# Attention front end re-paced: masked-query copies merged on GpSimd, the low-part split of Q and K spread over two steps, and layer-norm of x issued one step sooner

A Trainium2 kernel in raw Bass, reviewed for correctness before it was run.

## The reference

~~~python
import numpy as np
import jax
import jax.numpy as jnp
def _softmax(x, axis=-1):
    return jax.nn.softmax(x, axis=axis)
def _gelu(x):
    return jax.nn.gelu(x, approximate=True)
def _silu(x):
    return jax.nn.silu(x)
def _sigmoid(x):
    return jax.nn.sigmoid(x)
def _layernorm(x, axis=-1, eps=1e-05):
    m = jnp.mean(x, axis=axis, keepdims=True)
    v = jnp.var(x, axis=axis, keepdims=True)
    return (x - m) / jnp.sqrt(v + eps)
def _scatter_add(tgt, idx, src, axis=0):
    return tgt.at[idx].add(src)
def _segment_sum(src, seg, n):
    return jax.ops.segment_sum(src, seg, n)
kernel_name = 'mk_xattn_ffn_d1_seqx_r8_f58787'
def setup_inputs(seed: int=0):
    np.random.seed(seed)
    _w = jnp.asarray
    def _rec_inputs():
        import jax
        import jax.numpy as jnp
        _rk = jax.random.key(seed)
        x = -0.0002928 + 1 * jax.random.normal(jax.random.fold_in(_rk, 1), (64, 64, 128), jnp.float32)
        _lenS = 64 - jax.random.randint(jax.random.fold_in(_rk, 7), (64,), 0, max(1, 64 // 4) + 1, jnp.int32)
        _lenS2 = 64 - jax.random.randint(jax.random.fold_in(_rk, 8), (64,), 0, max(1, 64 // 4) + 1, jnp.int32)
        _ctx_1024P = jax.random.normal(jax.random.fold_in(_rk, 11), (64, 16, 128), jnp.float32)
        _ctx_1024c = jax.random.dirichlet(jax.random.fold_in(_rk, 511), 0.3 * jnp.ones((16,), jnp.float32), (64, 64))
        _ctx_1024t = jnp.einsum('bsk,bkd->bsd', _ctx_1024c, _ctx_1024P)
        _ctx_1024t = _ctx_1024t * jax.lax.rsqrt(jnp.mean(jnp.square(_ctx_1024t)) + 1e-12) * 0.953939
        ctx_1024 = -1.39393e-06 + 0.999914 * (_ctx_1024t + 0.3 * jax.random.normal(jax.random.fold_in(_rk, 611), (64, 64, 128), jnp.float32))
        _validS = jnp.arange(64)[None, :] < _lenS[:, None]
        _validS2 = jnp.arange(64)[None, :] < _lenS2[:, None]
        _causal = jnp.tril(jnp.ones((64, 64), dtype=bool))
        mask_Bx16xSxS2_ff0 = jnp.where(jnp.ones((64, 16, 64, 64), dtype=bool), 0.0, -1000000000.0).astype(jnp.float32)
        return (x, ctx_1024, mask_Bx16xSxS2_ff0)
    x, ctx_1024, mask_Bx16xSxS2_ff0 = _rec_inputs()
    def _L0_xattn_setup():
        import jax, jax.numpy as jnp
        import numpy as np
        B, S, D = (2, 256, 128)
        H = 16
        DH = D // H
        LAMBDA_INIT = 0.8
        EPS = 1e-05
        SCALE = 1.0 / np.sqrt(DH)
        key = jax.random.key(seed)
        ks = jax.random.split(key, 13)
        inp = {'query': jax.random.normal(ks[0], (B, S, D), jnp.float32), 'key': jax.random.normal(ks[1], (B, S, D), jnp.float32), 'value': jax.random.normal(ks[2], (B, S, D), jnp.float32), 'attn_mask': jnp.zeros((B, H, S, S), jnp.float32), 'W_q': jax.random.normal(ks[3], (D, 2 * DH * H), jnp.float32) * 0.02, 'W_k': jax.random.normal(ks[4], (D, 2 * DH * H), jnp.float32) * 0.02, 'W_v': jax.random.normal(ks[5], (D, DH * H), jnp.float32) * 0.02, 'W_o': jax.random.normal(ks[6], (DH * H, D), jnp.float32) * 0.02, 'lambda_q1': jax.random.normal(ks[7], (H, DH), jnp.float32) * 0.1, 'lambda_k1': jax.random.normal(ks[8], (H, DH), jnp.float32) * 0.1, 'lambda_q2': jax.random.normal(ks[9], (H, DH), jnp.float32) * 0.1, 'lambda_k2': jax.random.normal(ks[10], (H, DH), jnp.float32) * 0.1, 'rms_scale': jnp.ones((DH,), jnp.float32)}
        return inp
    _L0_xattn_all = _L0_xattn_setup()
    _L0_xattn_in = {k: v for k, v in _L0_xattn_all.items() if k in ('W_q', 'W_k', 'W_v', 'W_o', 'lambda_q1', 'lambda_k1', 'lambda_q2', 'lambda_k2', 'rms_scale')}
    del _L0_xattn_all
    def _L0_ffn_setup():
        import jax, jax.numpy as jnp
        import numpy as np
        DMODEL = 128
        N_EXPERTS = 32
        EXPERT_SIZE = 64
        N_HEADS = 4
        WEIGHT_SCALE = 1.0
        key = jax.random.key(seed)
        k0, k1, k2, k3 = jax.random.split(key, 4)
        x = jax.random.normal(k0, (2, 256, DMODEL), dtype=jnp.float32)
        expert_sel = jax.random.normal(k1, (N_EXPERTS, DMODEL), dtype=jnp.float32) * DMODEL ** (-0.5)
        keys = jax.random.normal(k2, (N_EXPERTS, DMODEL, EXPERT_SIZE), dtype=jnp.float32) * DMODEL ** (-0.5)
        values = jax.random.normal(k3, (N_EXPERTS, EXPERT_SIZE, DMODEL), dtype=jnp.float32) * (N_EXPERTS * EXPERT_SIZE) ** (-0.5)
        return {'x': x, 'expert_sel': expert_sel, 'keys': keys, 'values': values}
    _L0_ffn_all = _L0_ffn_setup()
    _L0_ffn_in = {k: v for k, v in _L0_ffn_all.items() if k in ('expert_sel', 'keys', 'values')}
    del _L0_ffn_all
    return {'x': x, 'ctx_1024': ctx_1024, 'mask_Bx16xSxS2_ff0': mask_Bx16xSxS2_ff0, 'L0_xattn_W_q': _L0_xattn_in['W_q'], 'L0_xattn_W_k': _L0_xattn_in['W_k'], 'L0_xattn_W_v': _L0_xattn_in['W_v'], 'L0_xattn_W_o': _L0_xattn_in['W_o'], 'L0_xattn_lambda_q1': _L0_xattn_in['lambda_q1'], 'L0_xattn_lambda_k1': _L0_xattn_in['lambda_k1'], 'L0_xattn_lambda_q2': _L0_xattn_in['lambda_q2'], 'L0_xattn_lambda_k2': _L0_xattn_in['lambda_k2'], 'L0_xattn_rms_scale': _L0_xattn_in['rms_scale'], 'L0_ffn_expert_sel': _L0_ffn_in['expert_sel'], 'L0_ffn_keys': _L0_ffn_in['keys'], 'L0_ffn_values': _L0_ffn_in['values']}
def reference(x, ctx_1024, mask_Bx16xSxS2_ff0, L0_xattn_W_q, L0_xattn_W_k, L0_xattn_W_v, L0_xattn_W_o, L0_xattn_lambda_q1, L0_xattn_lambda_k1, L0_xattn_lambda_q2, L0_xattn_lambda_k2, L0_xattn_rms_scale, L0_ffn_expert_sel, L0_ffn_keys, L0_ffn_values):
    import jax
    import jax.numpy as jnp
    def _L0_xattn_ref(query, key, value, attn_mask, W_q, W_k, W_v, W_o, lambda_q1, lambda_k1, lambda_q2, lambda_k2, rms_scale):
        import jax, jax.numpy as jnp
        import numpy as np
        B, S, D = (2, 256, 128)
        H = 16
        DH = D // H
        LAMBDA_INIT = 0.8
        EPS = 1e-05
        SCALE = 1.0 / np.sqrt(DH)
        b, s, _ = value.shape
        q = (query @ W_q).reshape(b, s, H, 2 * DH).transpose(0, 2, 1, 3)
        k = (key @ W_k).reshape(b, s, H, 2 * DH).transpose(0, 2, 1, 3)
        v = (value @ W_v).reshape(b, s, H, DH).transpose(0, 2, 1, 3)
        q1, q2 = (q[..., :DH], q[..., DH:])
        k1, k2 = (k[..., :DH], k[..., DH:])
        lam = jnp.exp(jnp.sum(lambda_q1 * lambda_k1, -1)) - jnp.exp(jnp.sum(lambda_q2 * lambda_k2, -1)) + LAMBDA_INIT
        lam = lam[None, :, None, None]
        s1 = jnp.einsum('bhqd,bhkd->bhqk', q1, k1) * SCALE + attn_mask
        s2 = jnp.einsum('bhqd,bhkd->bhqk', q2, k2) * SCALE + attn_mask
        attn = jax.nn.softmax(s1, axis=-1) - lam * jax.nn.softmax(s2, axis=-1)
        out = jnp.einsum('bhqk,bhkd->bhqd', attn, v)
        rms = jnp.sqrt(jnp.mean(out * out, axis=-1, keepdims=True) + EPS)
        out = out / rms * rms_scale
        out = out * (1.0 - LAMBDA_INIT)
        out = out.transpose(0, 2, 1, 3).reshape(b, s, H * DH)
        return out @ W_o
    def _L0_ffn_ref(x, expert_sel, keys, values):
        import jax, jax.numpy as jnp
        import numpy as np
        DMODEL = 128
        N_EXPERTS = 32
        EXPERT_SIZE = 64
        N_HEADS = 4
        WEIGHT_SCALE = 1.0
        B, S, D = x.shape
        xt = x.reshape(-1, D)
        N = xt.shape[0]
        sel_logits = jnp.einsum('nd,ed->ne', xt, expert_sel)
        gates = jax.nn.sigmoid(sel_logits)
        sel_val, sel_idx = jax.lax.top_k(gates, N_HEADS)
        gate_full = jnp.zeros_like(gates).at[jnp.arange(N)[:, None], sel_idx].set(sel_val)
        scores = jax.nn.relu(jnp.einsum('nd,edf->nef', xt, keys))
        scores = scores * gate_full[:, :, None]
        out = jnp.einsum('nef,efv->nv', scores, values)
        return out.reshape(B, S, -1)
    x = x + _L0_xattn_ref(_layernorm(x, axis=-1), ctx_1024, ctx_1024, mask_Bx16xSxS2_ff0, L0_xattn_W_q, L0_xattn_W_k, L0_xattn_W_v, L0_xattn_W_o, L0_xattn_lambda_q1, L0_xattn_lambda_k1, L0_xattn_lambda_q2, L0_xattn_lambda_k2, L0_xattn_rms_scale)
    x = x + _L0_ffn_ref(_layernorm(x, axis=-1), L0_ffn_expert_sel, L0_ffn_keys, L0_ffn_values)
    return x
_drawn_inputs = setup_inputs
def setup_inputs(seed=0):
    import zlib
    import numpy as np
    out = dict(_drawn_inputs(seed))
    spreads = {'L0_xattn_rms_scale': (1.0, 0.6)}
    factors = {'L0_xattn_W_q': 3.433,
     'L0_xattn_W_k': 3.575,
     'L0_xattn_lambda_q1': 8.0,
     'L0_xattn_lambda_k1': 8.0,
     'L0_xattn_lambda_q2': 8.0,
     'L0_xattn_lambda_k2': 8.0}
    for name, (base, spread) in spreads.items():
        noise = np.random.default_rng([zlib.crc32(name.encode()), seed]).standard_normal(out[name].shape)
        drawn = base * np.exp(spread * noise) if base else spread * noise
        out[name] = jnp.asarray(drawn.astype(out[name].dtype))
    for name, factor in factors.items():
        out[name] = (out[name] * factor).astype(out[name].dtype)
    return out
~~~

## The kernel before

This version passed the check below.

Parts that the change does not touch are left out, as marked.

~~~python
from contextlib import ExitStack
import concourse.bass as bass
from concourse import mybir
ALU = mybir.AluOpType
ACT = mybir.ActivationFunctionType
AX = mybir.AxisListType
F32 = mybir.dt.float32
F16 = mybir.dt.float16
BF16 = mybir.dt.bfloat16
I32 = mybir.dt.int32
P = 128
B, S, D = 64, 64, 128
H, DH = 16, 8
E, F, TOPK = 32, 64, 4
LAMBDA_INIT = 0.8
EPS = 1e-5
QK_SCALE = DH ** -0.5
NT = B * S // P
NG = 4
NU = NT * NG
HP = H // 2
NC = 8
TC = NT // NC
CW = TC * P
FT = E * F // P
EPT = P // F
KW, VW = E * F, FT * D
PIECE = 640
OW = 2 * HP * 2 * 9
RSQRT_MAGIC = float(0x5F3759DF)
HIDE = -3.0e38
NOMATCH = 3.0e38
DOWN_LAG = 4
SHIFT_LAG = 2
EXP_LAG = 3
LOW_LAG = 4
TURN_LAG = 6
COPY_LAG = 7
PV_LAG = 8
OUT_LAG = 9
TB = 4
NB = NT // TB
def some(v):
    return not isinstance(v, int) or v > 0
def unit(i, e, g, lag):
    back, g2 = divmod(g - lag, NG)
    return i + back, (e + back) % TB, g2
def tile(i, e, ahead):
    return i + ahead, (e + ahead) % TB
def has(c, ahead):
# ... lines 51 to 53 left out
def xattn_ffn(nc, x, ctx_in, mask, W_q, W_k, W_v, W_o, lq1, lk1, lq2, lk2, rms_scale,
              expert_sel, keys, values, out):
    with ExitStack() as stack:
        def sb(name, shape, dt=F32):
            return stack.enter_context(nc.sbuf_tensor(name, shape, dt))
        def sem(name):
            return stack.enter_context(nc.semaphore(name))
# ... lines 61 to 142 left out
        bank = [stack.enter_context(nc.psum_tensor(f"bank{r}", [P, 512], F32)) for r in range(8)]
# ... lines 144 to 228 left out
        N_W = 16 * 3
        N_LAM = 16 * 4
        N_EW = 16 * 2
        N_WP = 16 * (2 * 2 * HP)
        block = stack.enter_context(nc.Block())
        @block.sync
        def _(sp):
# ... lines 236 to 259 left out
            for a in range(4):
                src = (lq1, lk1, lq2, lk2)[a].rearrange("(o h) d -> o (h d)", o=1)
                sp.dma_start(lam_in[:, a, :], src.to_broadcast([P, H * DH])).then_inc(lam_in_s, 16)
            sp.dma_start(ew[:, 0:KW].rearrange("d (e f) -> d e f", e=E),
                         keys.rearrange("e d f -> d e f")).then_inc(ew_in, 16)
# ... lines 265 to 272 left out
            for b in range(2):
                for hp in range(HP):
                    r0 = (HP * b + hp) * DH
                    src = W_o.rearrange("(hp j d) n -> hp d j n", j=2, d=DH)[hp]
                    sp.dma_start(wo_raw[r0:r0 + DH, :, :], src).then_inc(wp_in, 16)
                    sp.dma_start(rms_col[r0:r0 + DH, :],
                                 rms_scale.rearrange("(d o) -> d o", o=1)).then_inc(wp_in, 16)
                next_loads(NT - TB + b, b)
            for e in range(2, TB):
                next_loads(NT - TB + e, e)
        @block.gpsimd
        def _(pool):
            nc.gpsimd.memset(ident[:, :], 0.0).then_inc(ident0, 1)
            pool.wait_ge(ident0, 1)
            nc.gpsimd.affine_select(out=ident[:, :], in_=ident[:, :], compare_op=ALU.not_equal, fill=1.0,
                                    base=0, pattern=[[-1, P]], channel_multiplier=1).then_inc(ident_ok, 1)
            for e in range(TB):
                nc.gpsimd.memset(v_lo[e][:, :, :, :, :], 0.0).then_inc(v_init, 1)
                nc.gpsimd.memset(v_hi[e][:, :, :, :, :], 0.0).then_inc(v_init, 1)
            pool.wait_ge(v_init, 2 * TB)
            for e in range(TB):
                for b in range(2):
                    r = slice(64 * b, 64 * b + 64)
                    nc.gpsimd.memset(v_hi[e][r, :, :, b, 8:9].rearrange("p n j v -> p (n j) v"), 1.0).then_inc(v_init, 1)
            def weights_low(t, cols):
                pool.wait_ge(ew_hi_ok, t)
                nc.gpsimd.tensor_tensor(ew_lo[:, cols], ew[:, cols], ew_hi[:, cols], ALU.subtract).then_inc(ew_lo_ok, 1)
            pool.wait_ge(heads_ok, 1)
            def one_head(i, e, part, h):
                if not real(i):
                    return
                q, qm = ((q_hi, qm_hi), (q_lo, qm_lo))[part]
                pool.wait_ge((qk_hi, qk_lo)[part], 2 * i + 1)
                if some(i - 1):
                    pool.wait_ge(scored, NG * (i - 1))
                kept = head_cols[:, :].unsqueeze(1).unsqueeze(3).to_broadcast([P, 2, NG, S])
                src = q[e % 2][:, h * P:(h + 1) * P].rearrange("p (n s) -> p n s", n=2).unsqueeze(2)
                nc.gpsimd.tensor_tensor(qm[e % 2][:, 2 * h:2 * h + 2, :, :], src.to_broadcast([P, 2, NG, S]), kept,
                                        ALU.mult).then_inc(qm_ready, 1)
            def low_part(i, e, g):
                if not real(i):
                    return
                n = NG * i + g
                pool.wait_ge(high, n + 1)
                if some(n - 3):
                    pool.wait_ge(turned, n - 3)
                nc.gpsimd.tensor_tensor(p_lo[g][:, :, :].rearrange("p a k -> p (a k)"),
                                        prob[4 * (e % 2) + g][:, :, :, :].rearrange("p a b k -> p (a b k)"),
                                        p_hi[g][:, :, :].rearrange("p a k -> p (a k)"),
                                        ALU.subtract).then_inc(low, 1)
            def heads(c, part):
                os_c = os_all[:, bass.ts(c, TC), :].rearrange("p i (n v) -> p (i n) v", v=9)
                if part == 0:
                    pool.wait_ge(inv_done, c + 1)
                    if some(c):
                        pool.wait_ge(on_done, c)
                    nc.gpsimd.tensor_tensor(om[:, :, :, :].rearrange("p n h v -> p (n h) v"), os_c[:, :, 0:8],
                                            linv[:, :, :].rearrange("p n h -> p (n h)").unsqueeze(2).to_broadcast([P, P, 8]),
                                            ALU.mult).then_inc(pool_own, 1)
                if part == 1:
                    pool.wait_ge(pool_own, 2 * c + 1)
                    nc.gpsimd.tensor_tensor(oc[:, :, :], om[:, :, 0, :], om[:, :, 1, :], ALU.subtract).then_inc(pool_own, 1)
                if part == 2:
                    pool.wait_ge(pool_own, 2 * c + 2)
                    nc.gpsimd.tensor_tensor(osq[:, :, :], oc[:, :, :], oc[:, :, :], ALU.mult).then_inc(sq_done, 1)
            def scale_heads(c):
                pool.wait_ge(rr_done, c + 1)
                if some(c):
                    pool.wait_ge(otr_done, c)
                nc.gpsimd.tensor_tensor(on[:, :, :], oc[:, :, :],
                                        sq_y[:, 0:64].unsqueeze(2).to_broadcast([P, 64, 8]),
                                        ALU.mult).then_inc(on_done, 1)
            def low_hidden(c, f):
                n = FT * c + f
                pool.wait_ge(gh_high, n + 1)
                if some(n - 7):
                    pool.wait_ge(used, n - 7)
                nc.gpsimd.tensor_tensor(gh_lo[f % 8][:, :], ghid[f % 4][:, :], gh_hi[f % 8][:, :],
                                        ALU.subtract).then_inc(gh_low, 1)
            def chunk(c):
                for f in range(FT):
                    low_hidden(c, f)
                    if f == 6 and has(c, 2):
                        scale_heads(c + 2)
                    if f in (11, 13, 14) and has(c, 3):
                        heads(c + 3, (11, 13, 14).index(f))
            def head_start(k):
                for c, first in enumerate((2, 8, 21)):
                    if first <= k < first + 3:
                        heads(c, k - first)
                if k == 7:
                    scale_heads(0)
                if k == 20:
                    scale_heads(1)
            def tile_steps(i, e, last=False):
                for g in range(NG):
                    if g == 2:
                        one_head(*tile(i, e, 1), 0, 1)
                    low_part(*unit(i, e, g, LOW_LAG))
                    if g == 1:
                        one_head(*tile(i, e, 1), 0, 0)
                    if g == 2:
                        one_head(*tile(i, e, 1), 1, 0)
                    if g == 3:
                        one_head(*tile(i, e, 1), 1, 1)
                    if last:
                        head_start(i * NG + g - (NT - TB) * NG)
            for part in range(2):
                for h in range(2):
                    one_head(0, 0, part, h)
            for e in range(TB):
                tile_steps(e, e)
            with pool.Fori(1, NB - 1) as t:
                for e in range(TB):
                    tile_steps(TB * t + e, e)
                    if e == 0:
                        weights_low(t, bass.ts(t - 1, PIECE))
            weights_low(NB - 1, slice(PIECE * (NB - 2), KW + VW))
            for e in range(TB + 3):
                tile_steps(NT - TB + e, e % TB, True)
            pool.wait_ge(turned, NU)
            chunk(0)
            with pool.Fori(0, NC // 2 - 2) as u:
                chunk(2 * u + 1)
                chunk(2 * u + 2)
            for c in range(NC - 3, NC):
                chunk(c)
        @block.tensor
        def _(pe):
# ... lines 402 to 413 left out
            def project_waits(i):
# ... lines 415 to 417 left out
                if some(i):
                    pe.wait_ge(qk_lo, 2 * i)
            def project_v(i, e):
                if not real(i):
                    return
                pe.matmul(m_ps[:, 2 * P:3 * P], xc_t[e % 2][:, 1, :], wv[:, :], start=True,
                          stop=True, skip_group_check=True).then_inc(vp_done, 1)
            def project_qk(i, e):
                if not real(i):
                    return
                for h in range(2):
                    pe.matmul(m2_ps[:, h * P:(h + 1) * P], wq[:, h, :], xc_t[e % 2][:, 0, :], start=(h == 0), stop=True,
                              skip_group_check=True)
                for h in range(2):
                    mm = pe.matmul(m2_ps[:, (2 + h) * P:(3 + h) * P], wk[:, h, :], xc_t[e % 2][:, 1, :],
                                   start=False, stop=True, skip_group_check=True)
                mm.then_inc(qk_done, 1)
            def scores(i, e, g):
                if not real(i):
                    return
                n = NG * i + g
                if g == 0:
                    pe.wait_ge(qm_ready, 4 * i + 4)
                    pe.wait_ge(qk_lo, 2 * i + 2)
                if some(n - 1):
                    pe.wait_ge(masked, n - 1)
                rows = slice(32 * g, 32 * g + 32)
                for p in range(2):
                    for h in range(2):
                        for b in range(2):
                            o = ((p * 2 + h) * 2 + b) * S
                            for a, (ql, kl) in enumerate(((qm_hi, k_hi), (qm_hi, k_lo), (qm_lo, k_hi))):
                                mm = pe.matmul(sc_ps[g % 2][:, o:o + S],
                                               ql[e % 2][rows, 2 * h + b, 2 * p:2 * p + 2, :].rearrange("p j s -> p (j s)"),
                                               kl[e % 2][rows, h, b * S:b * S + S],
                                               start=(o == 0 and a == 0), stop=(a == 2), skip_group_check=True)
                mm.then_inc(scored, 1)
            def turn(i, e, g):
                if not real(i):
                    return
                n = NG * i + g
# ... lines 459 to 461 left out
                pt = pt_ps[g % 2][:, :].bitcast(F16)
                for part, src in enumerate((p_hi, p_lo)):
                    for a in range(4):
                        o = (4 * part + a) * P
                        mm = pe.transpose(pt[:, o:o + P], src[g][:, a, :], ident_h[:, :])
                mm.then_inc(turned, 1)
            def attend(i, e, g):
# ... lines 469 to 478 left out
                for p in range(2):
                    for h in range(2):
                        o = (((g % 2) * 2 + p) * 2 + h) * 36
                        for a, (part, v) in enumerate(((0, v_hi), (0, v_lo), (1, v_hi))):
                            mm = pe.matmul(o_ps[g // 2][:, o:o + 36], p_t[g % 2][:, part, 2 * p + h, :],
                                           v[e][:, 2 * g + p, :, :, :].rearrange("p j b v -> p (j b v)"),
                                           start=(g % 2 == 0 and o == 0 and a == 0), stop=(a == 2),
# ... lines 486 to 582 left out
            def head_start(k):
                if k == 10:
                    pe.wait_ge(qk_lo, 2 * NT)
                    turn_heads(0)
                if k == 12:
# ... lines 588 to 601 left out
            def tile_steps(i, e, turns, last=False):
                for g in range(NG):
                    scores(i, e, g)
                    turn(*unit(i, e, g, TURN_LAG))
                    if g == 1:
                        pre_turn_waits(*tile(i, e, 2), turns + (e + 2) // TB + 1)
                    if g == 2:
                        project_waits(i + 2)
                    attend(*unit(i, e, g, PV_LAG))
                    if g == 1:
                        pre_turn(*tile(i, e, 2))
                    if g == 2:
                        project_v(*tile(i, e, 2))
                    if g == 3:
                        project_qk(*tile(i, e, 2))
                    if last:
                        head_start(i * NG + g - (NT - TB) * NG)
# ... lines 619 to 657 left out
        def _(act):
            act.wait_ge(ident_ok, 1)
            for a in range(3):
                r = slice(32 * a, 32 * a + 32)
                nc.scalar.copy(spread[r, :].rearrange("p (e f) -> p e f", e=E),
                               ident[r, r].unsqueeze(2).to_broadcast([E, E, F])).then_inc(spread_ok, 1)
            act.wait_ge(w_in, N_W)
            for raw, w in ((wq_raw, wq), (wk_raw, wk)):
                for h in range(2):
                    src = raw[:, :].rearrange("p (n a d) -> p n a d", n=H, a=2)[:, :, h, :]
                    nc.scalar.copy(w[:, h, :].rearrange("p (n d) -> p n d", n=H), src).then_inc(w_perm, 1)
            def pre_turn_out(i, e):
                if not real(i):
                    return
                act.wait_ge(tr_done, i + 1)
                if some(i - 1):
                    act.wait_ge(qk_done, i - 1)
                    act.wait_ge(vp_done, i - 1)
                nc.scalar.copy(xc_t[e % 2][:, :, :].rearrange("p a t -> p (a t)"), m_ps[:, 0:2 * P]).then_inc(xt_ready, 1)
            def qk_high(i, e):
                if not real(i):
                    return
                act.wait_ge(qk_done, i + 1)
                if some(i - 1):
                    act.wait_ge(qm_ready, 4 * (i - 1))
                    act.wait_ge(scored, NG * (i - 1))
                    act.wait_ge(qk_lo, 2 * (i - 1))
                nc.scalar.mul(q_hi[e % 2][:, :], m2_ps[:, 0:2 * P], QK_SCALE).then_inc(qk_hi, 1)
                nc.scalar.copy(k_hi[e % 2][:, :, :].rearrange("p h t -> p (h t)"), m2_ps[:, 2 * P:4 * P]).then_inc(qk_hi, 1)
            def v_high(i, e):
                if not real(i):
                    return
                act.wait_ge(vp_done, i + 1)
                if some(i - 3):
                    act.wait_ge(pv_done, NG * (i - 3))
                elif i == 0:
                    act.wait_ge(v_init, 4 * TB)
                for b in range(2):
                    r = slice(64 * b, 64 * b + 64)
                    nc.scalar.copy(v_hi[e][r, :, :, b, 0:8].rearrange("p n j v -> p (n j) v"),
                                   m_ps[r, 2 * P:3 * P].rearrange("p (n v) -> p n v", v=DH)).then_inc(v_hi_out, 1)
            def exponent(i, e, g):
                if not real(i):
# ... lines 701 to 723 left out
            def sums_out(i, e, g):
# ... lines 725 to 727 left out
                act.wait_ge(pv_done, NG * i + g + 1)
                src = o_ps[m][0:64, 0:288].rearrange("p (n v) -> p n v", v=36)[:, :, 0:18]
                dst = os_all[0:64, bass.ds(i, 1), :].rearrange("p i (b n v) -> p (i n) b v", b=2, v=9)
                nc.scalar.copy(dst[:, 8 * m:8 * m + 8, :, :], src.rearrange("p n (b v) -> p n b v", b=2)).then_inc(o_out_a, 1)
            def weights_high(cols):
                nc.scalar.copy(ew_hi[:, cols], ew[:, cols]).then_inc(ew_hi_ok, 1)
# ... lines 734 to 743 left out
            def logits_out(c):
                act.wait_ge(lg_done, c + 1)
                if some(c):
                    act.wait_ge(parts_done, c)
                src = t_ps[:, 0:TC * E]
                nc.scalar.activation(sig[:, :, :].rearrange("p i e -> p (i e)"), src, ACT.Exp, scale=-1.0).then_inc(lg_out, 1)
                nc.scalar.copy(logit[:, :, :].rearrange("p i e -> p (i e)"), src).then_inc(lg_out, 1)
            def gates_out(c, r):
                act.wait_ge(gtr_done, c + 1)
# ... lines 753 to 858 left out
        def _(dve):
# ... lines 860 to 869 left out
            class Chain(Own):
                SEQ = 37
# ... lines 872 to 879 left out
            dve.wait_ge(ident_ok, 1)
            nc.vector.tensor_reduce(head_cols[:, :], ident[:, :].rearrange("p (g j d) -> p j g d", g=NG, j=NG),
                                    AX.XY, ALU.add).then_inc(heads_ok, 1)
            nc.vector.tensor_copy(ident_h[:, :], ident[:, :]).then_inc(consts_ok, 1)
            def root_estimate(ch, v, y):
                ch(nc.vector.tensor_scalar(y.bitcast(I32), v.bitcast(I32), -0.5, RSQRT_MAGIC, ALU.mult, ALU.add))
            def newton(ch, v, y, w, done=None):
                ch(nc.vector.tensor_tensor(w, y, y, ALU.mult))
                ch(nc.vector.scalar_tensor_tensor(out=w, in0=w, scalar=-0.5, in1=v, op0=ALU.mult, op1=ALU.mult))
                ins = nc.vector.scalar_tensor_tensor(out=y, in0=w, scalar=1.5, in1=y, op0=ALU.add, op1=ALU.mult)
                if done:
                    ins.then_inc(done, 1)
                else:
                    ch(ins)
            def rsqrt(ch, v, y, w, done=None):
# ... lines 895 to 898 left out
            def moments(ch, st, mn, vr, tm):
                ch.add(nc.vector.tensor_tensor(tm, st[:, :, 1], st[:, :, 4], ALU.subtract))
                ch.add(nc.vector.tensor_tensor(mn, st[:, :, 1], st[:, :, 4], ALU.add))
                ch.add(nc.vector.tensor_tensor(vr, st[:, :, 2], st[:, :, 5], ALU.add))
                ch.wait()
                ch.add(nc.vector.tensor_tensor(tm, tm, tm, ALU.mult))
                ch.add(nc.vector.tensor_scalar(mn, mn, 0.5, None, ALU.mult))
                ch.wait()
                ch(nc.vector.scalar_tensor_tensor(out=vr, in0=tm, scalar=float(D) / 4, in1=vr,
                                                  op0=ALU.mult, op1=ALU.add))
            def norm_params(a, b):
                moments(one, stats[:, a:b, :], mean[:, a:b], var[:, a:b], tmp[:, a:b])
                one(nc.vector.tensor_scalar(var[:, a:b], var[:, a:b], 1.0 / D, EPS, ALU.mult, ALU.add))
                rsqrt(one, var[:, a:b], rstd[:, a:b], tmp[:, a:b])
            def norm_x(i, e):
                if not real(i):
                    return
                if some(i - 1):
                    dve.wait_ge(tr_done, i - 1)
                nc.vector.tensor_scalar(xn[e % 2][:, :], x_all[:, i, :], mean[:, bass.ds(i, 1)], rstd[:, bass.ds(i, 1)],
                                        ALU.subtract, ALU.mult).then_inc(xn_ready, 1)
            dve.wait_ge(x_in[0], 16)
            def x_stats(a, b):
                for i in range(a, b):
                    nc.vector.bn_stats(stats[:, i, :], x_all[:, i, :]).then_inc(dve_own, 1)
                own[0] += b - a
            x_stats(0, X0)
            dve.wait_ge(dve_own, own[0])
            norm_params(0, X0)
            norm_x(0, 0)
            norm_x(1, 1)
            nc.vector.tensor_copy(ident_bf[:, :], ident[:, :]).then_inc(consts_ok, 1)
            def qk_low(i, e):
                if not real(i):
                    return
                dve.wait_ge(qk_hi, 2 * i + 2)
                if some(i - 1):
                    dve.wait_ge(qm_ready, 4 * (i - 1))
                    dve.wait_ge(scored, NG * (i - 1))
                nc.vector.scalar_tensor_tensor(out=q_lo[e % 2][:, :], in0=m2_ps[:, 0:2 * P], scalar=QK_SCALE,
                                               in1=q_hi[e % 2][:, :], op0=ALU.mult, op1=ALU.subtract).then_inc(qk_lo, 1)
                nc.vector.tensor_tensor(k_lo[e % 2][:, :, :].rearrange("p h t -> p (h t)"), m2_ps[:, 2 * P:4 * P],
                                        k_hi[e % 2][:, :, :].rearrange("p h t -> p (h t)"), ALU.subtract).then_inc(qk_lo, 1)
            def v_low(i, e):
                if not real(i):
                    return
                dve.wait_ge(v_hi_out, 2 * i + 2)
                if some(i - 3):
                    dve.wait_ge(pv_done, NG * (i - 3))
                for b in range(2):
                    r = slice(64 * b, 64 * b + 64)
                    nc.vector.tensor_tensor(v_lo[e][r, :, :, b, 0:8].rearrange("p n j v -> p (n j) v"),
                                            m_ps[r, 2 * P:3 * P].rearrange("p (n v) -> p n v", v=DH),
                                            v_hi[e][r, :, :, b, 0:8].rearrange("p n j v -> p (n j) v"),
                                            ALU.subtract).then_inc(v_lo_out, 1)
            def add_mask(i, e, g, nth):
                if not real(i):
                    return
                n = NG * i + g
                dve.wait_ge(scored, n + 1)
                if g == 0:
                    dve.wait_ge(mask_in[e % 2], 32 * nth)
                if some(n - 7):
                    dve.wait_ge(low, n - 7)
                m = mask_sb[e % 2][:, g, :, :, :].rearrange("p r b k -> p r (b k)").unsqueeze(2).to_broadcast([P, 2, 2, P])
                nc.vector.tensor_tensor(prob[4 * (e % 2) + g][:, :, :, :].rearrange("p (r h) b k -> p r h (b k)", r=2),
                                        sc_ps[g % 2][:, :].rearrange("p (r h k) -> p r h k", r=2, h=2),
# ... lines 966 to 973 left out
            def shift(i, e, g):
# ... lines 975 to 978 left out
                pr = prob[4 * (e % 2) + g][:, :, :, :].rearrange("p a b k -> p (a b) k")
                nc.vector.tensor_tensor(pr, pr, rowmax[g][:, :].unsqueeze(2).to_broadcast([P, 8, S]),
                                        ALU.subtract).then_inc(shifted, 1)
            def sums_out(i, e, g):
                if not real(i):
                    return
                m = g // 2
                dve.wait_ge(pv_done, NG * i + g + 1)
                src = o_ps[m][64:128, 0:288].rearrange("p (n v) -> p n v", v=36)[:, :, 18:36]
                dst = os_all[64:128, bass.ds(i, 1), :].rearrange("p i (b n v) -> p (i n) b v", b=2, v=9)
                nc.vector.tensor_copy(dst[:, 8 * m:8 * m + 8, :, :], src.rearrange("p n (b v) -> p n b v", b=2)).then_inc(o_out_v, 1)
            def lambda_sums():
                dve.wait_ge(lam_in_s, N_LAM)
                for a in range(2):
                    one(nc.vector.tensor_tensor(lam_prod[:, a, :], lam_in[:, 2 * a, :], lam_in[:, 2 * a + 1, :], ALU.mult))
                nc.vector.tensor_reduce(lam_sum[:, :, :].rearrange("p a h -> p (a h)"),
                                        lam_prod[:, :, :].rearrange("p a (h d) -> p (a h) d", d=DH),
                                        AX.X, ALU.add).then_inc(lam_sums, 1)
            def lambdas():
                dve.wait_ge(lam_exps, 1)
                one(nc.vector.tensor_tensor(lam_all[:, :], lam_exp[:, 0, :], lam_exp[:, 1, :], ALU.subtract))
                one(nc.vector.tensor_scalar(lam_all[:, :], lam_all[:, :], LAMBDA_INIT, None, ALU.add))
                for j in range(2):
# ... lines 1002 to 1004 left out
            def selectors_low():
                dve.wait_ge(sel_hi_ok, 1)
                nc.vector.tensor_tensor(sel_lo[:, :], o_ps[0][:, 0:E], sel_hi[:, :], ALU.subtract).then_inc(sel_lo_ok, 1)
            def inverse_sums(c):
                if some(c):
                    dve.wait_ge(sq_done, c)
                os_c = os_all[:, bass.ts(c, TC), :].rearrange("p i (n v) -> p (i n) v", v=9)
                nc.vector.reciprocal(linv[:, :, :].rearrange("p n h -> p (n h)").unsqueeze(2),
                                     os_c[:, :, 8:9]).then_inc(inv_own, 1)
                dve.wait_ge(inv_own, c + 1)
                lv = linv[:, :, 1].rearrange("p (i n) -> p i n", i=TC)
                lm = lam[:, :, :].rearrange("p b n -> p (b n)").unsqueeze(1).to_broadcast([P, TC, 2 * HP])
                nc.vector.tensor_tensor(lv, lv, lm, ALU.mult).then_inc(inv_done, 1)
            def mean_squares(c, ch):
                dve.wait_ge(sq_done, c + 1)
                if some(c):
                    dve.wait_ge(on_done, c)
                ch(nc.vector.tensor_reduce(sq_v[:, 0:64], osq[:, :, :], AX.X, ALU.add))
                ch.add(nc.vector.tensor_scalar(sq_v[:, 0:64], sq_v[:, 0:64], 1.0 / DH, EPS, ALU.mult, ALU.add))
            def residual(c, ps=w_ps):
                dve.wait_ge(wo_done, c + 1)
# ... lines 1026 to 1035 left out
            def variances(c, ch):
                ch(nc.vector.tensor_scalar(sq_v[:, 64:64 + TC], fvar[:, :], 1.0 / D, EPS, ALU.mult, ALU.add))
            def normalise(c):
                dve.wait_ge(rr_done, c + 2)
                if some(c):
                    dve.wait_ge(ftr_done, c)
                for ii in range(TC):
                    nc.vector.tensor_scalar(fn[:, ii, :], x_all[:, bass.ds(c * TC + ii, 1), :].rearrange("p i d -> p (i d)"),
                                            fmean[:, ii:ii + 1], sq_y[:, 64 + ii:65 + ii],
                                            ALU.subtract, ALU.mult).then_inc(fn_done, 1)
            def norm_low(c, r):
                dve.wait_ge(fnh_out, c + 1)
                if some(c - 1):
                    dve.wait_ge(h_done, FT * (c - 1))
                nc.vector.tensor_tensor(fn_lo[r][:, :], t_ps[:, :], fn_hi[r][:, :], ALU.subtract).then_inc(fnl_out, 1)
            def sigmoid(c, ch):
                dve.wait_ge(lg_out, 2 * c + 2)
# ... lines 1053 to 1063 left out
            def gate_parts(c, ch):
                ch(nc.vector.scalar_tensor_tensor(out=gate[:, :, :].rearrange("p i e -> p (i e)"),
                                                  in0=rest[:, :, :].rearrange("p i e -> p (i e)"), scalar=HIDE,
                                                  in1=sig[:, :, :].rearrange("p i e -> p (i e)"),
                                                  op0=ALU.is_equal, op1=ALU.mult))
                if some(c):
                    dve.wait_ge(gtr_done, c)
                ch(nc.vector.tensor_copy(gpart[:, :, 0, :], gate[:, :, :]))
                ch(nc.vector.tensor_tensor(gate[:, :, :], gate[:, :, :], gpart[:, :, 0, :], ALU.subtract))
                ch(nc.vector.tensor_copy(gpart[:, :, 1, :], gate[:, :, :]))
                nc.vector.tensor_tensor(gpart[:, :, 2, :], gate[:, :, :], gpart[:, :, 1, :], ALU.subtract).then_inc(parts_done, 1)
            def apply_gate(c, f):
                n = FT * c + f
                dve.wait_ge(relu_done, n + 1)
                dve.wait_ge(g_done, n + 1)
                if some(n - 3):
                    dve.wait_ge(gh_low, n - 3)
                nc.vector.tensor_tensor(ghid[f % 4][:, :], g_ps[f % 2][:, :], hid[f % 4][:, :], ALU.mult).then_inc(gated, 1)
            def final_add(c):
                dve.wait_ge(y_turned, c + 1)
                xc = x_all[:, bass.ts(c, TC), :].rearrange("p i d -> p (i d)")
                nc.vector.tensor_tensor(xc, xc, w_ps[:, :], ALU.add).then_inc(y_sum, 1)
            def chunk(c, r):
                ch = Chain(c)
                cols = slice(0, 64 + TC) if has(c, 2) else slice(64, 64 + TC)
                roots = sq_v[:, cols], sq_y[:, cols], sq_w[:, cols]
                for f in range(FT):
# ... lines 1091 to 1108 left out
                    if f == 9 and has(c, 1):
                        norm_low(c + 1, 1 - r)
                    if f == 10 and has(c, 3):
                        inverse_sums(c + 3)
                    if f == 11 and has(c, 1):
                        sigmoid(c + 1, ch)
                    if f == 12 and has(c, 1):
                        choose(c + 1, ch)
                    if f == 13 and has(c, 1):
                        gate_parts(c + 1, ch)
                    if f == 14 and has(c, 2):
                        residual(c + 2)
                assert not has(c, 2) or ch.n == Chain.SEQ, ch.n
            def first_start(k):
                if k == 0:
                    dve.wait_ge(x_in[1], 16)
                if k < 7:
                    x_stats(X0 + 4 * k, X0 + 4 * k + 4)
                if k == 7:
                    dve.wait_ge(dve_own, own[0])
                    norm_params(X0, NT)
                if k == 5:
                    lambda_sums()
                if k == 10:
                    lambdas()
            def head_start(k):
                if k == 0:
                    inverse_sums(0)
                if k == 6:
                    mean_squares(0, one)
                    one.wait()
                    rsqrt(one, sq_v[:, 0:64], sq_y[:, 0:64], sq_w[:, 0:64], rr_done)
                if k == 7:
                    inverse_sums(1)
                if k == 13:
                    residual(0, m_ps)
                    token_stats(0, one)
# ... lines 1146 to 1149 left out
                if k == 15:
                    rsqrt(one, sq_v[:, :], sq_y[:, :], sq_w[:, :], rr_done)
                    normalise(0)
                if k == 17:
                    norm_low(0, 0)
                if k == 19:
                    sigmoid(0, one)
                if k == 20:
                    choose(0, one)
                if k == 21:
                    gate_parts(0, one)
                if k == 22:
                    inverse_sums(2)
                if k == 24:
                    residual(1)
            def tile_steps(i, e, nth, beside=None):
                for g in range(NG):
                    if g == 0:
                        norm_x(*tile(i, e, 2))
                        v_low(*tile(i, e, 1))
                    if g == 1:
                        qk_low(*tile(i, e, 1))
                    add_mask(i, e, g, nth)
                    row_max(*unit(i, e, g, 1))
                    shift(*unit(i, e, g, SHIFT_LAG))
                    if g % 2 == 0:
                        sums_out(*unit(i, e, g, OUT_LAG))
                    if beside:
                        beside((i * NG + g) if i < TB else i * NG + g - (NT - TB) * NG)
            v_low(0, 0)
            qk_low(0, 0)
            selectors_low()
            for e in range(TB):
                tile_steps(e, e, e // 2 + 1, first_start)
            with dve.Fori(1, NB - 1) as t:
                for e in range(TB):
                    tile_steps(TB * t + e, e, 2 * t + e // 2 + 1)
            for e in range(TB + 3):
                tile_steps(NT - TB + e, e % TB, 2 * (NB - 1) + e // 2 + 1, head_start)
            dve.wait_ge(low, NU)
            chunk(0, 0)
            with dve.Fori(0, NC // 2 - 2) as u:
                chunk(2 * u + 1, 1)
                chunk(2 * u + 2, 0)
            for c in range(NC - 3, NC):
                chunk(c, c % 2)
            final_add(NC - 1)
_INS = ['x', 'ctx_1024', 'mask_Bx16xSxS2_ff0', 'L0_xattn_W_q', 'L0_xattn_W_k', 'L0_xattn_W_v', 'L0_xattn_W_o',
        'L0_xattn_lambda_q1', 'L0_xattn_lambda_k1', 'L0_xattn_lambda_q2', 'L0_xattn_lambda_k2',
        'L0_xattn_rms_scale', 'L0_ffn_expert_sel', 'L0_ffn_keys', 'L0_ffn_values']
_OUTS = [((B, S, D), 'float32')]
def kernel(**inputs):
# ... lines 1202 to 1207 left out
    for name in _INS:
        a = _np.ascontiguousarray(inputs[name])
        arrays[f"in_{name}_dram"] = a
        args.append(nc.dram_tensor(f"in_{name}_dram", a.shape, _mybir.dt.from_np(a.dtype), kind="ExternalInput").ap())
    for i, (shape, dtype) in enumerate(_OUTS):
        dt = _mybir.dt.from_np(_np.dtype(dtype))
        args.append(nc.dram_tensor(f"out_{i}_dram", shape, dt, kind="ExternalOutput").ap())
# ... lines 1215 to 1218 left out
~~~

## The change

The change evens out per-tile work across the engines. GpSimd builds each head-masked query part in one [P, 4, NG, S] multiply instead of two half-size ones, so `qm_ready` counts two per tile. VectorE computes the low part of q at step 1 and of k at step 2. It also normalises x three tiles ahead at the end of step 3, so that TensorE finds the next x tile ready. The remaining layer-norm statistics are finished one step earlier to feed that sooner use.

~~~diff
--- before.py
+++ after.py
@@ -297,19 +297,18 @@
             def weights_low(t, cols):
                 pool.wait_ge(ew_hi_ok, t)
                 nc.gpsimd.tensor_tensor(ew_lo[:, cols], ew[:, cols], ew_hi[:, cols], ALU.subtract).then_inc(ew_lo_ok, 1)
             pool.wait_ge(heads_ok, 1)
-            def one_head(i, e, part, h):
+            def one_head(i, e, part):
                 if not real(i):
                     return
                 q, qm = ((q_hi, qm_hi), (q_lo, qm_lo))[part]
                 pool.wait_ge((qk_hi, qk_lo)[part], 2 * i + 1)
                 if some(i - 1):
                     pool.wait_ge(scored, NG * (i - 1))
-                kept = head_cols[:, :].unsqueeze(1).unsqueeze(3).to_broadcast([P, 2, NG, S])
-                src = q[e % 2][:, h * P:(h + 1) * P].rearrange("p (n s) -> p n s", n=2).unsqueeze(2)
-                nc.gpsimd.tensor_tensor(qm[e % 2][:, 2 * h:2 * h + 2, :, :], src.to_broadcast([P, 2, NG, S]), kept,
-                                        ALU.mult).then_inc(qm_ready, 1)
+                kept = head_cols[:, :].unsqueeze(1).unsqueeze(3).to_broadcast([P, 4, NG, S])
+                src = q[e % 2][:, :].rearrange("p (n s) -> p n s", n=4).unsqueeze(2).to_broadcast([P, 4, NG, S])
+                nc.gpsimd.tensor_tensor(qm[e % 2][:, :, :, :], src, kept, ALU.mult).then_inc(qm_ready, 1)
             def low_part(i, e, g):
                 if not real(i):
                     return
                 n = NG * i + g
@@ -365,22 +364,17 @@
                 if k == 20:
                     scale_heads(1)
             def tile_steps(i, e, last=False):
                 for g in range(NG):
-                    if g == 2:
-                        one_head(*tile(i, e, 1), 0, 1)
                     low_part(*unit(i, e, g, LOW_LAG))
                     if g == 1:
-                        one_head(*tile(i, e, 1), 0, 0)
+                        one_head(*tile(i, e, 1), 0)
                     if g == 2:
-                        one_head(*tile(i, e, 1), 1, 0)
-                    if g == 3:
-                        one_head(*tile(i, e, 1), 1, 1)
+                        one_head(*tile(i, e, 1), 1)
                     if last:
                         head_start(i * NG + g - (NT - TB) * NG)
-            for part in range(2):
-                for h in range(2):
-                    one_head(0, 0, part, h)
+            one_head(0, 0, 0)
+            one_head(0, 0, 1)
             for e in range(TB):
                 tile_steps(e, e)
             with pool.Fori(1, NB - 1) as t:
                 for e in range(TB):
@@ -436,9 +430,9 @@
                 if not real(i):
                     return
                 n = NG * i + g
                 if g == 0:
-                    pe.wait_ge(qm_ready, 4 * i + 4)
+                    pe.wait_ge(qm_ready, 2 * i + 2)
                     pe.wait_ge(qk_lo, 2 * i + 2)
                 if some(n - 1):
                     pe.wait_ge(masked, n - 1)
                 rows = slice(32 * g, 32 * g + 32)
@@ -678,9 +672,9 @@
                 if not real(i):
                     return
                 act.wait_ge(qk_done, i + 1)
                 if some(i - 1):
-                    act.wait_ge(qm_ready, 4 * (i - 1))
+                    act.wait_ge(qm_ready, 2 * (i - 1))
                     act.wait_ge(scored, NG * (i - 1))
                     act.wait_ge(qk_lo, 2 * (i - 1))
                 nc.scalar.mul(q_hi[e % 2][:, :], m2_ps[:, 0:2 * P], QK_SCALE).then_inc(qk_hi, 1)
                 nc.scalar.copy(k_hi[e % 2][:, :, :].rearrange("p h t -> p (h t)"), m2_ps[:, 2 * P:4 * P]).then_inc(qk_hi, 1)
@@ -927,19 +921,21 @@
             norm_params(0, X0)
             norm_x(0, 0)
             norm_x(1, 1)
             nc.vector.tensor_copy(ident_bf[:, :], ident[:, :]).then_inc(consts_ok, 1)
-            def qk_low(i, e):
+            def qk_low(i, e, part):
                 if not real(i):
                     return
                 dve.wait_ge(qk_hi, 2 * i + 2)
                 if some(i - 1):
-                    dve.wait_ge(qm_ready, 4 * (i - 1))
+                    dve.wait_ge(qm_ready, 2 * (i - 1))
                     dve.wait_ge(scored, NG * (i - 1))
-                nc.vector.scalar_tensor_tensor(out=q_lo[e % 2][:, :], in0=m2_ps[:, 0:2 * P], scalar=QK_SCALE,
-                                               in1=q_hi[e % 2][:, :], op0=ALU.mult, op1=ALU.subtract).then_inc(qk_lo, 1)
-                nc.vector.tensor_tensor(k_lo[e % 2][:, :, :].rearrange("p h t -> p (h t)"), m2_ps[:, 2 * P:4 * P],
-                                        k_hi[e % 2][:, :, :].rearrange("p h t -> p (h t)"), ALU.subtract).then_inc(qk_lo, 1)
+                if part == 0:
+                    nc.vector.scalar_tensor_tensor(out=q_lo[e % 2][:, :], in0=m2_ps[:, 0:2 * P], scalar=QK_SCALE,
+                                                   in1=q_hi[e % 2][:, :], op0=ALU.mult, op1=ALU.subtract).then_inc(qk_lo, 1)
+                else:
+                    nc.vector.tensor_tensor(k_lo[e % 2][:, :, :].rearrange("p h t -> p (h t)"), m2_ps[:, 2 * P:4 * P],
+                                            k_hi[e % 2][:, :, :].rearrange("p h t -> p (h t)"), ALU.subtract).then_inc(qk_lo, 1)
             def v_low(i, e):
                 if not real(i):
                     return
                 dve.wait_ge(v_hi_out, 2 * i + 2)
@@ -1123,9 +1119,9 @@
                 if k == 0:
                     dve.wait_ge(x_in[1], 16)
                 if k < 7:
                     x_stats(X0 + 4 * k, X0 + 4 * k + 4)
-                if k == 7:
+                if k == 6:
                     dve.wait_ge(dve_own, own[0])
                     norm_params(X0, NT)
                 if k == 5:
                     lambda_sums()
@@ -1164,21 +1160,24 @@
                     residual(1)
             def tile_steps(i, e, nth, beside=None):
                 for g in range(NG):
                     if g == 0:
-                        norm_x(*tile(i, e, 2))
                         v_low(*tile(i, e, 1))
-                    if g == 1:
-                        qk_low(*tile(i, e, 1))
+                    if g in (1, 2):
+                        qk_low(*tile(i, e, 1), g - 1)
                     add_mask(i, e, g, nth)
                     row_max(*unit(i, e, g, 1))
                     shift(*unit(i, e, g, SHIFT_LAG))
                     if g % 2 == 0:
                         sums_out(*unit(i, e, g, OUT_LAG))
+                    if g == 3:
+                        norm_x(*tile(i, e, 3))
                     if beside:
                         beside((i * NG + g) if i < TB else i * NG + g - (NT - TB) * NG)
             v_low(0, 0)
-            qk_low(0, 0)
+            qk_low(0, 0, 0)
+            qk_low(0, 0, 1)
+            norm_x(2, 2)
             selectors_low()
             for e in range(TB):
                 tile_steps(e, e, e // 2 + 1, first_start)
             with dve.Fori(1, NB - 1) as t:
~~~

## The check

The check is the build for the chip, then a run in the instruction-level simulator with its race detector on. The run must end, and the outputs must be finite and agree with the reference within bounds. The ways it can end:

A. it passes
B. a data race: two accesses to the same memory (SBUF, PSUM or DRAM) that nothing orders, a PSUM bank conflict among them
C. a semaphore race: a wait that different increments can meet, or an increment or clear that is not ordered with a wait and can change what the wait sees
D. deadlock or hang: instructions wait on each other for ever, whether the build finds the cycle, the simulator stops, or the run times out
E. NaN or inf turns up in an output or on the way
F. wrong values: finite, but they differ from the reference by more than the check allows
G. a read of memory that was never written or still holds another tile's data, or an access out of bounds
H. the build refuses the kernel: no space, an operand or instruction that the hardware rules do not allow, or a check of the builder such as low-precision accumulation
I. the chip stops the program with an error

## The review, before the run

**`qm_ready` recount (highest risk).** Pool now increments twice per tile, once per part.
- PE waits `2 * i + 2` before scores of tile i, so both parts of tiles 0..i are written.
- ACT and DVE wait `2 * (i - 1)`, which covers tiles 0..i-2, the last users of the same `e % 2` slot.
- All three visible waits were rescaled. A stale `4 * i` wait would hang, but the omitted gap in `project_waits` is three lines, enough for the `real` guard and one other wait.
- Only Pool increments this semaphore, in order.

**Shape of the merged multiply.** `q` is 256 wide, as ACT writes `m2_ps[:, 0:2 * P]`, so `(n s)` with n=4 gives s=64. The old index `2*h + n` equals the new n, and PE reads `2 * h + b`. Both broadcasts keep three free dimensions, as before. Reuse of `qm` is still held by `scored >= NG * (i - 1)`.

**Split `qk_low`.** The order of increments on `qk_lo` is unchanged: q first, then k.
- Pool's part 1 waits `2 * i + 1`, which is exactly the q increment.
- `scores` waits `2 * i + 2`, and `project_waits(i)` waits `2 * i` before `m2_ps` is overwritten.
- Each half repeats the full waits, so `k_lo[e % 2]` is not rewritten before tile i-2 is scored.

**Deadlock from the later k half.** PE in tile j, g=2 waits for `qk_lo >= 2j+4`, now produced at the start of DVE's g=2.
- To get there DVE needs `scored >= 4j+2`, given by `scores(j, 1)`, which PE has passed.
- DVE also needs `low >= 4j-6`, whose last increment comes at Pool unit 4j-3.
- `sums_out` at g=0 needs attend unit 4j-9, which PE issued at unit 4j-1.
- Nothing there needs PE beyond its wait.
- Pool at g=2 waits `qk_lo >= 2j+3` from DVE's g=1. That needs `scores(j, 0)`, whose `qm_ready` came from Pool's previous tile.
- In the tail, PE's `head_start(10)` waits `qk_lo >= 64`. The last increment is now at DVE unit k=10, ahead of `add_mask`, and needs `qk_hi >= 64`, `qm_ready >= 60` and `scored >= 120`. All of these are already produced or independent of that PE wait.

**`norm_x` moved.** Tile i+3 at the end of tile i is almost the old position, the start of tile i+1. It crosses only the g=3 `beside` call.
- The slot wait `tr_done >= i-1` is inside `norm_x`. For tile i+3 it means `tr_done >= i+2`, satisfied by `pre_turn(i+1)` in PE's tile i-1 (the prologue for i=0).
- Tile 2 is now issued by `norm_x(2, 2)`, and tile 3 at k=3. The loop reaches 27+3=30, the tail issues 31, and `real` drops the rest. No tile is skipped or repeated.
- The slot parity of `(e + 3) % TB` matches the tile number.

**Statistics for tiles 4 to 31 (least trusted place).** `norm_x(4)` now runs at k=7, before `beside(7)`. With `norm_params` left at k==7 it would read unwritten `mean` and `rstd`.
- The diff moves it to k==6, after `x_stats(28, 32)` in the same call, behind `dve.wait_ge(dve_own, own[0])`.
- X0 is 4, since seven groups of four must reach NT=32. Tile 3 is therefore covered by `norm_params(0, X0)`.
- The Trainium skill's VectorE page says program order does not make a same-engine read safe. The `one(...)` chain waits after its last `rstd` write, which closes this.

**Implied orderings.** Moving `norm_x(2, 2)` ahead of `selectors_low()` removes an implied order on `o_ps[0]`. The first attend is at unit 8, after PE waits on `masked` values that follow `selectors_low`.

**PSUM.** DVE reads `m2_ps` only after both ACT reads (`qk_hi >= 2i+2`), and PE writes it only after both DVE reads. The `m_ps` accesses keep their order.

**Numerics.** The operations and dtypes are the same, so values should not change.

Chances: A 93%, B 2%, C 1%, D 2%, E 0.3%, F 0.7%, G 0.5%, H 0.4%, I 0.1%.
Forecast: A

## The result

The version passed the check.

## Which parts matter

Each of these was run through the same check:

- the change without its part at lines 440 to 682 (from `pe.wait_ge(qm_ready, 4 * i + 4)`) of the kernel before: deadlocked ("DeadlockException: Deadlock detected! / simulate(): machine quiescent with 8 timeline(s) still parked — deadlock: /   core 0 I-1131: parked on SemWait { wait: SyncWait { sync_type: semaphore, id: 139, ant_name: Some("qm_ready"), wait_mode: sem_ge_imm, wait_value: Some(4), wait_reg: None }, receive_overhead_ns: 12 }")

## Why

**The new `qm_ready` count is the part that a run decides.** GpSimd now raises `qm_ready` once per part, so two per tile. `scores` asks for `pe.wait_ge(qm_ready, 2 * i + 2)`, which means both parts of tiles 0 to i are written. ACT and DVE ask for `2 * (i - 1)`, which covers tiles 0 to i-2, the last of which read the same `e % 2` slot of q.

The run without lines 440 to 682 restores the old waits in PE and ACT and deadlocks with a waiter on `qm_ready` at 4. In code order:
- PE stands at `scores` of tile 0, g == 0, where `4 * i + 4` is 4. It comes before the commit of tile 0's scores.
- GpSimd has raised 2 for tile 0. Reaching 4 needs both parts of tile 1, and the second waits `qk_lo` at 2 * 1 + 1 = 3.
- That third `qk_lo` comes from `qk_low` of tile 1 on DVE, at g == 1 of tile 0. Before it, DVE must pass `dve.wait_ge(scored, n + 1)` at g == 0, that is `scored` at 1.
- `scored` reaches 1 only after the PE wait. PE waits for GpSimd, GpSimd for DVE and DVE for PE.

ACT's old wait is also 4 at tile 2. It stands behind `act.wait_ge(qk_done, i + 1)`, which needs `project_qk` of tile 2. PE issues that at g == 3 of tile 0, after the stuck wait, so the printed waiter is taken to be PE's.

By the code, a stale `4 * (i - 1)` in ACT or DVE alone would also hang, at tile 3. It asks for 8, tile 3's second part included. GpSimd can write tile 3 only after `qk_hi` and `qk_lo` reach 7, which `qk_high` and `qk_low` of tile 3 raise after that wait. Not run. A PE wait one too low would let PE read `qm_lo` with nothing in the printed code ordering it after the write. Not run.

**The merged multiply keeps its layout.** `rearrange("p (n s) -> p n s", n=4)` over 256 columns gives n = 2 * h + the old n, and PE still reads `2 * h + b`. A swapped order would give wrong values. Not run.

**The split of `qk_low` keeps its counts.** The q half comes first, then the k half, as before. GpSimd's second part waits `2 * i + 1`, the q half; `scores` waits `2 * i + 2`, both. PE at g == 2 of tile j waits in `project_waits(i + 2)` for `qk_lo` at 2j + 4, which DVE now raises at the start of its g == 2. Before that DVE needs `scored` at 4j + 2, already issued by `scores` at g == 1. Issuing the k half at g == 3 would put `scored` at 4j + 3 in front of it; PE commits `scores` of g == 2 before `project_waits`, so that place too would need its own tracing. Not run.

**The earlier `norm_x` needs the earlier statistics.** `norm_x` of tile 4 is issued at tile 1, g == 3, where k = 1 * 4 + 3 = 7, before `beside`. With `norm_params(X0, NT)` still at k == 7 it would read `mean` and `rstd` columns not yet written. At k == 6 the last `x_stats` comes first in the same call, and `dve.wait_ge(dve_own, own[0])` follows it. Not run. Its slot is held by `dve.wait_ge(tr_done, i - 1)` inside `norm_x`.

**Not settled.** The pass covers the whole version. Only the PE and ACT waits were tested by removal, and together; which of them is needed alone rests on the code. Whether the change is faster is shown by nothing here.

## On a chip

The pass says nothing of speed on a chip: the Trainium skill's SBUF page states that a VectorE instruction with two SBUF inputs contends with a GpSimd instruction that reads SBUF, and the later one blocks, so the merged, longer GpSimd multiply may move stalls. How much, and whether the values on a chip are the same, is shown by nothing here.

## The review in hindsight

The forecast was right. The deciding step was the recount of `qm_ready` against all three visible waits: `2 * i + 2` in PE and `2 * (i - 1)` in ACT and DVE. The review said that a stale `4 * i` wait would hang, and the run without the PE and ACT lines does deadlock with a waiter at 4. It gave no cycle for that claim; the cycle through `qk_lo` and `scored` at tile 0 could have been written from the printed code.

Its choice of least trusted place, the statistics moved to k == 6, was well reasoned: it counted `norm_x` of tile 4 at k = 7 ahead of `beside(7)`. No run tested that place alone.

## What to carry to other kernels

When instructions are merged and a semaphore gets fewer increments per trip, recount every wait on it in every engine: here, leaving two of them at the old count stopped the kernel at tile 0. Look for the cycle by asking what the producer needs for the extra increments and whether the waiter itself stands in front of that. When a consumer is moved earlier in a software pipeline, find the step at which its inputs are finished and compare the two within the same step, in the order in which the code issues them; then look for the wait that holds the read until the write has completed, since issue order alone does not, even on one engine.
